# First full version of a GNN layer plus top-2 MoE FFN on 6250 nodes: on-chip edge bucketing, gather/one-hot segment sums, router and experts, with hand-placed semaphores

A Trainium2 kernel in raw Bass, reviewed for correctness before it was run.

## The reference

~~~python
import numpy as np
import jax
import jax.numpy as jnp
def _softmax(x, axis=-1):
    return jax.nn.softmax(x, axis=axis)
def _gelu(x):
    return jax.nn.gelu(x, approximate=True)
def _silu(x):
    return jax.nn.silu(x)
def _sigmoid(x):
    return jax.nn.sigmoid(x)
def _layernorm(x, axis=-1, eps=1e-05):
    m = jnp.mean(x, axis=axis, keepdims=True)
    v = jnp.var(x, axis=axis, keepdims=True)
    return (x - m) / jnp.sqrt(v + eps)
def _scatter_add(tgt, idx, src, axis=0):
    return tgt.at[idx].add(src)
def _segment_sum(src, seg, n):
    return jax.ops.segment_sum(src, seg, n)
kernel_name = 'mk_gnn_ffn_d1_gnn_r8_130099'
def setup_inputs(seed: int=0):
    np.random.seed(seed)
    _w = jnp.asarray
    def _rec_inputs():
        import jax
        import jax.numpy as jnp
        _gk = jax.random.key(seed)
        x = -0.0006008 + 1.001 * jax.random.normal(jax.random.fold_in(_gk, 1), (6250, 256), jnp.float32)
        _s = jax.random.randint(jax.random.fold_in(_gk, 2), (50000,), 0, 6250, jnp.int32)
        _d = jax.random.randint(jax.random.fold_in(_gk, 3), (50000,), 0, 6250, jnp.int32)
        _loop = jnp.arange(6250, dtype=jnp.int32)
        src = jnp.concatenate([_s, _d, _loop])
        dst = jnp.concatenate([_d, _s, _loop])
        _o = jnp.argsort(dst, stable=True)
        src = src[_o]
        dst = dst[_o]
        return (x, src, dst)
    x, src, dst = _rec_inputs()
    def _L0_gnn_setup():
        import jax, jax.numpy as jnp
        import numpy as np
        N_NODES = 1250
        N_EDGES = 20000
        D = 256
        P = 2.0
        key = jax.random.key(seed)
        k1, k2, k3, k4 = jax.random.split(key, 4)
        X = jax.random.normal(k1, (N_NODES, D), dtype=jnp.float32)
        edge_index = jax.random.randint(k2, (2, N_EDGES), 0, N_NODES, dtype=jnp.int64)
        scale = 1.0 / np.sqrt(D)
        W_root = jax.random.normal(k3, (D, D), dtype=jnp.float32) * scale
        W_neigh = jax.random.normal(k4, (D, D), dtype=jnp.float32) * scale
        b = jnp.zeros((D,), dtype=jnp.float32)
        return {'X': X, 'edge_index': edge_index, 'W_root': W_root, 'W_neigh': W_neigh, 'b': b}
    _L0_gnn_all = _L0_gnn_setup()
    _L0_gnn_in = {k: v for k, v in _L0_gnn_all.items() if k in ('W_root', 'W_neigh', 'b')}
    del _L0_gnn_all
    def _L0_ffn_setup():
        import jax, jax.numpy as jnp
        import numpy as np
        E, D, H, TOP_K = (6, 256, 256, 2)
        ROUTER_H = D // 2
        key = jax.random.key(seed)
        ks = jax.random.split(key, 12)
        s = 1.0 / np.sqrt(D)
        sh = 1.0 / np.sqrt(H)
        sr = 1.0 / np.sqrt(ROUTER_H)
        return {'features': jax.random.normal(ks[0], (8, 512, D), dtype=jnp.float32), 'router_w1': jax.random.uniform(ks[1], (D, ROUTER_H), jnp.float32, -s, s), 'router_b1': jnp.zeros((ROUTER_H,), jnp.float32), 'router_w2': jax.random.uniform(ks[2], (ROUTER_H, E), jnp.float32, -sr, sr), 'router_b2': jnp.zeros((E,), jnp.float32), 'expert_w1': jax.random.uniform(ks[3], (E, D, H), jnp.float32, -s, s), 'expert_b1': jnp.zeros((E, H), jnp.float32), 'expert_w2': jax.random.uniform(ks[4], (E, H, H), jnp.float32, -sh, sh), 'expert_b2': jnp.zeros((E, H), jnp.float32), 'expert_w3': jax.random.uniform(ks[5], (E, H, D), jnp.float32, -sh, sh), 'expert_b3': jnp.zeros((E, D), jnp.float32)}
    _L0_ffn_all = _L0_ffn_setup()
    _L0_ffn_in = {k: v for k, v in _L0_ffn_all.items() if k in ('router_w1', 'router_b1', 'router_w2', 'router_b2', 'expert_w1', 'expert_b1', 'expert_w2', 'expert_b2', 'expert_w3', 'expert_b3')}
    del _L0_ffn_all
    return {'x': x, 'src': src, 'dst': dst, 'L0_gnn_W_root': _L0_gnn_in['W_root'], 'L0_gnn_W_neigh': _L0_gnn_in['W_neigh'], 'L0_gnn_b': _L0_gnn_in['b'], 'L0_ffn_router_w1': _L0_ffn_in['router_w1'], 'L0_ffn_router_b1': _L0_ffn_in['router_b1'], 'L0_ffn_router_w2': _L0_ffn_in['router_w2'], 'L0_ffn_router_b2': _L0_ffn_in['router_b2'], 'L0_ffn_expert_w1': _L0_ffn_in['expert_w1'], 'L0_ffn_expert_b1': _L0_ffn_in['expert_b1'], 'L0_ffn_expert_w2': _L0_ffn_in['expert_w2'], 'L0_ffn_expert_b2': _L0_ffn_in['expert_b2'], 'L0_ffn_expert_w3': _L0_ffn_in['expert_w3'], 'L0_ffn_expert_b3': _L0_ffn_in['expert_b3']}
def reference(x, src, dst, L0_gnn_W_root, L0_gnn_W_neigh, L0_gnn_b, L0_ffn_router_w1, L0_ffn_router_b1, L0_ffn_router_w2, L0_ffn_router_b2, L0_ffn_expert_w1, L0_ffn_expert_b1, L0_ffn_expert_w2, L0_ffn_expert_b2, L0_ffn_expert_w3, L0_ffn_expert_b3):
    import jax
    import jax.numpy as jnp
    def _L0_gnn_ref(X, edge_index, W_root, W_neigh, b):
        import jax, jax.numpy as jnp
        import numpy as np
        N_NODES = 1250
        N_EDGES = 20000
        D = 256
        P = 2.0
        n = X.shape[0]
        row, col = (edge_index[0], edge_index[1])
        ones = jnp.ones((row.shape[0],), dtype=X.dtype)
        deg = jax.ops.segment_sum(ones, row, num_segments=n)
        denom = jnp.maximum(deg, 1.0)[:, None]
        neigh_sum = jax.ops.segment_sum(X[col], row, num_segments=n)
        neigh_mean = neigh_sum / denom
        H = jax.nn.relu(X @ W_root + neigh_mean @ W_neigh + b)
        diffs = jnp.abs(H[row] - H[col]) ** P
        gg = jax.ops.segment_sum(diffs, row, num_segments=n) / denom
        return jnp.tanh(gg)
    def _L0_ffn_ref(features, router_w1, router_b1, router_w2, router_b2, expert_w1, expert_b1, expert_w2, expert_b2, expert_w3, expert_b3):
        import jax, jax.numpy as jnp
        import numpy as np
        E, D, H, TOP_K = (6, 256, 256, 2)
        ROUTER_H = D // 2
        rh = jax.nn.relu(features @ router_w1 + router_b1)
        expert_logits = jax.nn.softmax(rh @ router_w2 + router_b2, axis=-1)
        top_w, top_i = jax.lax.top_k(expert_logits, TOP_K)
        routing_weights = jax.nn.softmax(top_w, axis=-1)
        h1 = jax.nn.relu(jnp.einsum('bsd,edh->bseh', features, expert_w1) + expert_b1)
        h2 = jax.nn.relu(jnp.einsum('bseh,ehf->bsef', h1, expert_w2) + expert_b2)
        expert_out = jnp.einsum('bsef,efo->bseo', h2, expert_w3) + expert_b3
        sel = jnp.take_along_axis(expert_out, top_i[:, :, :, None], axis=2)
        combined = jnp.sum(sel * routing_weights[..., None], axis=2)
        return combined
    edge_index = jnp.stack([src, dst])
    x = x + _L0_gnn_ref(_layernorm(x, axis=-1), edge_index, L0_gnn_W_root, L0_gnn_W_neigh, L0_gnn_b)
    x = x + _L0_ffn_ref(_layernorm(x, axis=-1)[None], L0_ffn_router_w1, L0_ffn_router_b1, L0_ffn_router_w2, L0_ffn_router_b2, L0_ffn_expert_w1, L0_ffn_expert_b1, L0_ffn_expert_w2, L0_ffn_expert_b2, L0_ffn_expert_w3, L0_ffn_expert_b3)[0]
    return x
_drawn_inputs = setup_inputs
def setup_inputs(seed=0):
    import zlib
    import numpy as np
    out = dict(_drawn_inputs(seed))
    spreads = {'L0_gnn_b': (0.0, 0.1),
     'L0_ffn_router_b1': (0.0, 0.1),
     'L0_ffn_router_b2': (0.0, 0.1),
     'L0_ffn_expert_b1': (0.0, 0.767),
     'L0_ffn_expert_b2': (0.0, 0.325),
     'L0_ffn_expert_b3': (0.0, 0.1)}
    factors = {}
    for name, (base, spread) in spreads.items():
        noise = np.random.default_rng([zlib.crc32(name.encode()), seed]).standard_normal(out[name].shape)
        drawn = base * np.exp(spread * noise) if base else spread * noise
        out[name] = jnp.asarray(drawn.astype(out[name].dtype))
    for name, factor in factors.items():
        out[name] = (out[name] * factor).astype(out[name].dtype)
    return out
~~~

## The kernel

A first version; none has passed the check yet.

The kernel sorts the 106250 edges on chip into 128-edge tiles that each belong to one 128-node source block, using scans for ranks and an indirect scatter into a DRAM list. Two passes then gather neighbour rows and sum them with one-hot fp32 matmuls into an SBUF accumulator addressed by a register offset. The squared-difference aggregate is expanded into degree, sum and sum-of-squares terms. The node state stays in SBUF through layer norm, router, experts and store, and every dependency is an explicit event on a per-engine or per-DMA semaphore.

~~~python
from contextlib import ExitStack
import concourse.bass as bass
from concourse import mybir
F32 = mybir.dt.float32
F16 = mybir.dt.float16
I32 = mybir.dt.int32
U32 = mybir.dt.uint32
ALU = mybir.AluOpType
ACT = mybir.ActivationFunctionType
AX_X = mybir.AxisListType.X
P = 128
EPS = 1e-5
RING = 6
BANKS = 4
LAG = 2
TOP_PAD = 8
GROUP = 4
class Lane:
    def __init__(self, sem):
        self.sem, self.value = sem, 0
    def add(self, by):
        self.value += by
        return (self, self.value)
class Queue:
    def __init__(self, lane):
        self.steps, self.lane, self.seen = [], lane, {}
    def put(self, issue, after=(), lane=None, by=1):
        waits = []
        for other, value in after:
            if self.seen.get(id(other), 0) < value:
                self.seen[id(other)] = value
                waits.append((other.sem, value))
        lane = lane or self.lane
        self.steps.append((waits, issue, lane.sem, by))
        return lane.add(by)
    def dma(self, lane, out, in_, after=()):
        return self.put(lambda e: e.dma_start(out, in_), after, lane, 16)
    def wait(self, event):
        self.steps.append(([(event[0].sem, event[1])], None, None, 0))
    def run(self, engine):
        for waits, issue, sem, by in self.steps:
            for other, value in waits:
                engine.wait_ge(other, value)
            if issue is not None:
                issue(engine).then_inc(sem, by)
def gnn_moe_kernel(nc, x, src, dst, w_root, w_neigh, b_gnn, rw1, rb1, rw2, rb2,
                   ew1, eb1, ew2, eb2, ew3, eb3, out):
    N, D = x.shape
    E = src.shape[0]
    NE, _, HID = ew1.shape
    RH = rw1.shape[1]
    KD = D // P
    KH = HID // P
    NB = -(-N // P)
    LAST = N - (NB - 1) * P
    FULL, TAIL = divmod(E, P)
    T = FULL + (TAIL > 0)
    NT = (E + NB * (P - 1)) // P
    TJ = -(-NT // P)
    W1 = D + 2
    W2 = 2 * D
    CODE = 256
    with ExitStack() as ctx:
        def sb(name, shape, dt=F32):
            return ctx.enter_context(nc.sbuf_tensor(name, shape, dt))
        def lane(name):
            return Lane(ctx.enter_context(nc.semaphore(name)))
        xn_table = nc.dram_tensor("xn_table", [NB * P, D], F32, kind="Internal").ap()
        h_table = nc.dram_tensor("h_table", [NB * P, D], F32, kind="Internal").ap()
        edge_list = nc.dram_tensor("edge_list", [P * NT, 1], F32, kind="Internal").ap()
        block_of = nc.dram_tensor("block_of", [1, P * TJ], I32, kind="Internal").ap()
        node = sb("node", [P, NB, D])
        big = sb("big", [P, NB * W2])
        rank = big[:, 0:NB * T // 2 + 1].bitcast(F16)[:, 0:NB * T].rearrange("p (b t) -> p b t", b=NB)
        acc = big[:, :]
        xnT = big[:, 0:NB * D].rearrange("p (b k m) -> p b k m", b=NB, k=KD)
        spare = big[:, NB * D:]
        edges = sb("edges", [P, 4 * T])
        src_i = edges[:, 0:T].bitcast(I32)
        dst_i = edges[:, T:2 * T].bitcast(I32)
        code = edges[:, 2 * T:3 * T]
        place = edges[:, 3 * T:4 * T]
        scratch = big[:, NB * T // 2 + 1:]
        bucket_i = scratch[:, 0:T].bitcast(I32)
        bucket_h = scratch[:, T:2 * T].bitcast(F16)[:, 0:T]
        hot_h = [scratch[:, (2 + i) * T:(3 + i) * T].bitcast(F16)[:, 0:T] for i in range(2)]
        term = scratch[:, 4 * T:5 * T]
        work = sb("work", [P, RING * W2])
        rows = work[:, :].rearrange("p (r w) -> p r w", r=RING)
        hot = sb("hot", [P, RING, P])
        iota = sb("iota", [P, P])
        ident = sb("ident", [P, P])
        below = sb("below", [P, P])
        ones = sb("ones", [P, P])
        idx = sb("idx", [P, NT], U32)
        local = sb("local", [P, NT])
        totals = sb("totals", [P, NB])
        base = sb("base", [P, NB])
        small = sb("small", [P, 8, NB])
        small_i = sb("small_i", [P, 2, NB], I32)
        seg = sb("seg", [P, TJ])
        seg_k = sb("seg_k", [P, TJ])
        seg_i = sb("seg_i", [P, TJ], I32)
        offs = sb("offs", [1, P * TJ], I32)
        stats = sb("stats", [P, NB, 6])
        mv = sb("mv", [P, NB, 2])
        rstd = sb("rstd", [P, NB])
        nsc = sb("nsc", [P, 3, NB])
        deg = sb("deg", [P, NB])
        rden = sb("rden", [P, NB])
        wg = sb("wg", [P, 2 * KD, D])
        bg = sb("bg", [1, D])
        tmp = sb("tmp", [P, 2, 2 * D])
        lhs = sb("lhs", [P, 2, 2 * KD * P])
        ps = [ctx.enter_context(nc.psum_tensor(f"ps{i}", [P, 512], F32)) for i in range(8)]
        pe, dve, act, pool, sp = (Queue(lane(f"s_{n}")) for n in ("pe", "dve", "act", "pool", "sp"))
        m_src = dve.put(lambda e: e.memset(src_i[:, FULL:T], NB * P))
        m_dst = dve.put(lambda e: e.memset(dst_i[:, FULL:T], 0))
        l_edges = lane("l_edges")
        for t, a in ((src_i, src), (dst_i, dst)):
            got_edges = sp.dma(l_edges, t[:, 0:FULL], a[0:P * FULL].rearrange("(p t) -> p t", p=P))
            if TAIL:
                got_edges = sp.dma(l_edges, t[0:TAIL, FULL:T], a[P * FULL:E].rearrange("(p t) -> p t", t=1),
                                   after=[m_src, m_dst])
        z_node = dve.put(lambda e: e.memset(node[:, NB - 1, :], 0.0))
        l_x = lane("l_x")
        sp.dma(l_x, node[:, 0:NB - 1, :], x[0:(NB - 1) * P, :].rearrange("(b p) d -> p b d", p=P))
        got_x = sp.dma(l_x, node[0:LAST, NB - 1, :], x[(NB - 1) * P:N, :], after=[z_node])
        l_w = lane("l_w")
        sp.dma(l_w, wg[:, 0:KD, :], w_root.rearrange("(k p) n -> p k n", p=P))
        sp.dma(l_w, wg[:, KD:2 * KD, :], w_neigh.rearrange("(k p) n -> p k n", p=P))
        got_wg = sp.dma(l_w, bg[:, :], b_gnn.rearrange("(a n) -> a n", a=1))
        c_iota = pool.put(lambda e: e.iota(iota[:, :], [[1, P]], base=0, channel_multiplier=0,
                                           allow_small_or_imprecise_dtypes=True))
        c_segk = pool.put(lambda e: e.iota(seg_k[:, :], [[1, TJ]], base=0, channel_multiplier=TJ,
                                           allow_small_or_imprecise_dtypes=True))
        c_ones = pool.put(lambda e: e.memset(ones[:, :], 1.0))
        c_zero = pool.put(lambda e: e.memset(local[:, :], 0.0))
        z_id = pool.put(lambda e: e.memset(ident[:, :], 0.0))
        c_id = pool.put(lambda e: e.affine_select(out=ident[:, :], in_=ident[:, :], compare_op=ALU.not_equal,
                                                  fill=1.0, base=0, pattern=[[-1, P]], channel_multiplier=1),
                        after=[z_id])
        c_below = pool.put(lambda e: e.affine_select(out=below[:, :], in_=ones[:, :], compare_op=ALU.is_ge,
                                                     fill=0.0, base=-1, pattern=[[1, P]],
                                                     channel_multiplier=-1), after=[c_ones])
        l_zero = lane("l_zero")
        list_rows = edge_list.rearrange("(p k) a -> p (k a)", p=P)
        list_zeroed = sp.dma(l_zero, list_rows, local[:, :], after=[c_zero])
        v_bi = dve.put(lambda e: e.tensor_scalar(bucket_i, src_i, 7, None, ALU.logical_shift_right),
                       after=[got_edges])
        v_bh = dve.put(lambda e: e.tensor_copy(bucket_h, bucket_i), after=[v_bi])
        v_loc = dve.put(lambda e: e.tensor_scalar(bucket_i, src_i, P - 1, None, ALU.bitwise_and), after=[v_bh])
        v_code = dve.put(lambda e: e.scalar_tensor_tensor(code, dst_i, float(CODE), bucket_i, ALU.mult, ALU.add),
                         after=[v_loc])
        v_code = dve.put(lambda e: e.tensor_scalar(code, code, 1.0, None, ALU.add), after=[v_code])
        v_hot = {}
        v_scan = {}
        for b in range(NB):
            v_hot[b] = dve.put(lambda e, b=b: e.tensor_scalar(hot_h[b % 2], bucket_h, float(b), None, ALU.is_equal),
                               after=[v_bh] + ([v_scan[b - 2]] if b >= 2 else []))
            v_scan[b] = dve.put(lambda e, b=b: e.tensor_tensor_scan(rank[:, b, :], hot_h[b % 2], hot_h[b % 2],
                                                                    0.0, ALU.add, ALU.bypass),
                                after=[v_hot[b]])
        v_tot = dve.put(lambda e: e.tensor_copy(totals[:, :], rank[:, :, T - 1]), after=[v_scan[NB - 1]])
        pe.put(lambda e: e.matmul(ps[0][:, 0:NB], below[:, :], totals[:, :], start=True, stop=True),
               after=[v_tot, c_below])
        t_tot = pe.put(lambda e: e.matmul(ps[1][:, 0:NB], ones[:, :], totals[:, :], start=True, stop=True))
        cnt, nt_f, end_f, start_f = (small[:, i, :] for i in range(4))
        v = dve.put(lambda e: e.tensor_scalar(cnt, ps[1][:, 0:NB], float(P - 1), None, ALU.add), after=[t_tot])
        v = dve.put(lambda e: e.tensor_copy(small_i[:, 0, :], cnt), after=[v])
        v = dve.put(lambda e: e.tensor_scalar(small_i[:, 1, :], small_i[:, 0, :], 7, None, ALU.logical_shift_right),
                    after=[v])
        v = dve.put(lambda e: e.tensor_copy(nt_f, small_i[:, 1, :]), after=[v])
        v_end = dve.put(lambda e: e.tensor_tensor_scan(end_f, nt_f, nt_f, 0.0, ALU.add, ALU.bypass), after=[v])
        v = dve.put(lambda e: e.tensor_tensor(start_f, end_f, nt_f, ALU.subtract), after=[v_end])
        v = dve.put(lambda e: e.tensor_scalar(start_f, start_f, float(P), -1.0, ALU.mult, ALU.add), after=[v])
        v_base = dve.put(lambda e: e.tensor_tensor(base[:, :], ps[0][:, 0:NB], start_f, ALU.add), after=[v])
        v_place = v_base
        for b in range(NB):
            v_h = dve.put(lambda e, b=b: e.tensor_scalar(hot_h[b % 2], bucket_h, float(b), None, ALU.is_equal),
                          after=[v_scan[NB - 1]])
            if b == 0:
                v_place = dve.put(lambda e: e.scalar_tensor_tensor(place, rank[:, 0, :], base[:, 0:1], hot_h[0],
                                                                   ALU.add, ALU.mult), after=[v_h, v_base])
                continue
            v_t = dve.put(lambda e, b=b: e.scalar_tensor_tensor(term, rank[:, b, :], base[:, b:b + 1], hot_h[b % 2],
                                                                ALU.add, ALU.mult), after=[v_h, v_place])
            v_place = dve.put(lambda e: e.tensor_tensor(place, place, term, ALU.add), after=[v_t])
        place_i = bucket_i
        part_i = scratch[:, 2 * T:3 * T].bitcast(I32)
        v = dve.put(lambda e: e.tensor_copy(place_i, place), after=[v_place])
        v = dve.put(lambda e: e.tensor_scalar(part_i, place_i, P - 1, None, ALU.bitwise_and), after=[v])
        v = dve.put(lambda e: e.tensor_scalar(place_i, place_i, 7, None, ALU.logical_shift_right), after=[v])
        addr = edges[:, 0:T].bitcast(U32)
        v_addr = dve.put(lambda e: e.scalar_tensor_tensor(addr, part_i, float(NT), place_i, ALU.mult, ALU.add),
                         after=[v])
        assert TJ * NB <= 4 * D and 5 * T <= NB * (W2 - T // 2) - NB
        seen = tmp[:, :, :].rearrange("p a n -> p (a n)")[:, 0:TJ * NB].rearrange("p (j b) -> p j b", b=NB)
        v = dve.put(lambda e: e.tensor_tensor(seen, end_f.unsqueeze(1).to_broadcast([P, TJ, NB]),
                                              seg_k[:, :].unsqueeze(2).to_broadcast([P, TJ, NB]), ALU.is_le),
                    after=[v_end, c_segk])
        v = dve.put(lambda e: e.tensor_reduce(seg[:, :], seen, AX_X, ALU.add), after=[v])
        v = dve.put(lambda e: e.tensor_scalar(seg[:, :], seg[:, :], float(NB - 1), None, ALU.min), after=[v])
        v_seg = dve.put(lambda e: e.tensor_scalar(seg_i[:, :], seg[:, :], float(W2), None, ALU.mult), after=[v])
        l_seg = lane("l_seg")
        seg_out = sp.dma(l_seg, block_of.rearrange("a (p j) -> p (a j)", p=P), seg_i[:, :], after=[v_seg])
        got_offs = sp.dma(l_seg, offs[:, :], block_of, after=[seg_out])
        l_scatter = lane("l_scatter")
        for t in range(T):
            n = P if t < FULL else TAIL
            scattered = pool.put(lambda e, t=t, n=n: e.indirect_dma_start(
                out=edge_list, out_offset=bass.IndirectOffsetOnAxis(ap=addr[0:n, t:t + 1], axis=0),
                in_=code[0:n, t:t + 1], in_offset=None), after=[v_addr, list_zeroed], lane=l_scatter, by=16)
        def layer_norm_scales(stat_events):
            var, root, quot = nsc[:, 0, :], nsc[:, 1, :], nsc[:, 2, :]
            v0 = dve.put(lambda e: e.tensor_scalar(var, mv[:, :, 1], EPS, None, ALU.add), after=stat_events)
            a0 = act.put(lambda e: e.activation(root, var, ACT.Sqrt), after=[v0])
            v1 = dve.put(lambda e: e.reciprocal(quot, root), after=[a0])
            v1 = dve.put(lambda e: e.tensor_tensor(quot, quot, var, ALU.mult), after=[v1])
            v1 = dve.put(lambda e: e.tensor_tensor(root, root, quot, ALU.add), after=[v1])
            v1 = dve.put(lambda e: e.tensor_scalar(root, root, 0.5, None, ALU.mult), after=[v1])
            return dve.put(lambda e: e.reciprocal(rstd[:, :], root), after=[v1])
        stat = [dve.put(lambda e, b=b: e.bn_stats(stats[:, b, :], node[:, b, :]), after=[got_x]) for b in range(NB)]
        v = [dve.put(lambda e, b=b: e.bn_aggr(mv[:, b, :], stats[:, b, :]), after=[stat[b]]) for b in range(NB)]
        v_rstd = layer_norm_scales(v)
        l_tab = lane("l_tab")
        CH = 7
        for b in range(NB):
            v_xn = dve.put(lambda e, b=b: e.tensor_scalar(node[:, b, :], node[:, b, :], mv[:, b, 0:1], rstd[:, b:b + 1],
                                                          ALU.subtract, ALU.mult), after=[v_rstd])
            if b % CH == CH - 1 or b == NB - 1:
                b0 = b - b % CH
                xn_written = sp.dma(l_tab, xn_table[b0 * P:(b + 1) * P, :].rearrange("(b p) d -> p b d", p=P),
                                    node[:, b0:b + 1, :], after=[v_xn])
        l_list = lane("l_list")
        coded = edges[:, 0:NT]
        listed = sp.dma(l_list, coded, list_rows, after=[scattered])
        ci = edges[:, NT:2 * NT].bitcast(I32)
        cl = edges[:, 2 * NT:3 * NT].bitcast(I32)
        v = dve.put(lambda e: e.tensor_copy(ci, coded), after=[listed, v_place])
        dve.put(lambda e: e.tensor_scalar(cl, ci, CODE - 1, None, ALU.bitwise_and), after=[v])
        v_idx = dve.put(lambda e: e.tensor_scalar(idx[:, :], ci.bitcast(U32), 8, None, ALU.logical_shift_right))
        v_local = dve.put(lambda e: e.tensor_scalar(local[:, :], cl, -1.0, None, ALU.add), after=[v_idx])
        l_row = [lane(f"l_row{i}") for i in range(RING)]
        def edge_pass(table, table_written, width, first, square):
            ready = dve.put(lambda e: e.memset(acc, 0.0), after=first + [scattered])
            hot_at, got, squared, summed, added = {}, {}, {}, {}, {}
            def add(k):
                def issue(e):
                    off = e.value_load(offs[0:1, k:k + 1], min_val=0, max_val=(NB - 1) * W2)
                    block = acc[:, bass.ds(off, width)]
                    return e.tensor_tensor(block, ps[k % BANKS][:, 0:width], block, ALU.add)
                added[k] = dve.put(issue, after=[summed[k], added.get(k - 1, ready), got_offs])
            for k in range(NT + LAG):
                if k < NT:
                    free = [summed[k - RING]] if k >= RING else list(first)
                    got[k] = pool.put(lambda e, k=k: e.indirect_dma_start(
                        out=rows[:, k % RING, 0:D], out_offset=None, in_=table,
                        in_offset=bass.IndirectOffsetOnAxis(ap=idx[:, k:k + 1], axis=0)),
                        after=[v_idx, table_written] + free, lane=l_row[k % RING], by=16)
                    hot_at[k] = dve.put(lambda e, k=k: e.tensor_scalar(
                        hot[:, k % RING, :], iota[:, :], local[:, k:k + 1], None, ALU.is_equal),
                        after=[v_local, c_iota] + free)
                    need = [got[k], hot_at[k]]
                    if square:
                        squared[k] = act.put(lambda e, k=k: e.activation(
                            rows[:, k % RING, D:W2], rows[:, k % RING, 0:D], ACT.Square),
                            after=[got[k]] + free)
                        need.append(squared[k])
                    need += [added[k - BANKS]] if k >= BANKS else list(first)
                    summed[k] = pe.put(lambda e, k=k: e.matmul(
                        ps[k % BANKS][:, 0:width], hot[:, k % RING, :], rows[:, k % RING, 0:width],
                        start=True, stop=True), after=need)
                if k >= LAG:
                    add(k - LAG)
            return added[NT - 1]
        v_one = dve.put(lambda e: e.memset(rows[:, :, D:W1], 1.0), after=[v_addr, v_local])
        sums1 = edge_pass(xn_table, xn_written, W1, [v_one], False)
        by_block = acc.rearrange("p (b w) -> p b w", w=W2)
        v_deg = dve.put(lambda e: e.tensor_copy(deg[:, :], by_block[:, :, D]), after=[sums1])
        v = dve.put(lambda e: e.tensor_scalar(rden[:, :], deg[:, :], 1.0, None, ALU.max), after=[v_deg])
        v_rden = dve.put(lambda e: e.reciprocal(rden[:, :], rden[:, :]), after=[v])
        turned, moved, prod, h_at, h_written = {}, {}, {}, {}, None
        for b in range(NB):
            v_mean = dve.put(lambda e, b=b: e.tensor_scalar(tmp[:, b % 2, 0:D], by_block[:, b, 0:D], rden[:, b:b + 1],
                                                            None, ALU.mult),
                             after=[v_rden] + ([turned[b - 2]] if b >= 2 else []))
            for j in range(2 * KD):
                a = node[:, b, j * P:(j + 1) * P] if j < KD else tmp[:, b % 2, (j - KD) * P:(j - KD + 1) * P]
                turned[b] = pe.put(lambda e, b=b, j=j, a=a: e.transpose(ps[4 + b % 2][:, j * P:(j + 1) * P], a,
                                                                        ident[:, :]),
                                   after=[v_mean, c_id] + ([moved[b - 2]] if b >= 2 else []))
            moved[b] = act.put(lambda e, b=b: e.activation(lhs[:, b % 2, :], ps[4 + b % 2][:, :], ACT.Copy),
                               after=[turned[b]] + ([prod[b - 2]] if b >= 2 else []))
            for j in range(2 * KD):
                pe.put(lambda e, b=b, j=j: e.matmul(ps[6 + b % 2][:, 0:D], lhs[:, b % 2, j * P:(j + 1) * P],
                                                    wg[:, j, :], start=(j == 0), stop=False),
                       after=[moved[b], got_wg] + ([h_at[b - 2]] if b >= 2 else []))
            prod[b] = pe.put(lambda e, b=b: e.matmul(ps[6 + b % 2][:, 0:D], ones[0:1, :], bg[:, :],
                                                     start=False, stop=True))
            h_at[b] = dve.put(lambda e, b=b: e.tensor_scalar(node[:, b, :], ps[6 + b % 2][:, 0:D], 0.0, None, ALU.max),
                              after=[prod[b]])
            if b % CH == CH - 1 or b == NB - 1:
                b0 = b - b % CH
                h_written = sp.dma(l_tab, h_table[b0 * P:(b + 1) * P, :].rearrange("(b p) d -> p b d", p=P),
                                   node[:, b0:b + 1, :], after=[h_at[b], xn_written])
        sums2 = edge_pass(h_table, h_written, W2, [h_at[NB - 1], prod[NB - 1], turned[NB - 1]], True)
        sq = acc.rearrange("p (b w) -> p b w", w=W2)
        l_xr = [lane("l_xr0"), lane("l_xr1")]
        XG = RING
        xr = work[:, :].rearrange("p (h r d) -> p h r d", h=2, r=XG)
        used = {}
        x1_at, tanh_at = {}, {}
        for b in range(NB):
            g, r = divmod(b, XG)
            if r == 0:
                nb = min(XG, NB - b)
                full = min(nb, NB - 1 - b)
                wait_for = [sums2] + ([used[g - 2]] if g >= 2 else [])
                if full:
                    got = sp.dma(l_xr[g % 2], xr[:, g % 2, 0:full, :],
                                 x[b * P:(b + full) * P, :].rearrange("(b p) d -> p b d", p=P), after=wait_for)
                if full < nb:
                    zr = dve.put(lambda e, g=g, full=full: e.memset(xr[:, g % 2, full, :], 0.0), after=wait_for)
                    got = sp.dma(l_xr[g % 2], xr[0:LAST, g % 2, full, :], x[(NB - 1) * P:N, :], after=[zr])
            hd, t1 = tmp[:, b % 2, 0:D], tmp[:, b % 2, D:2 * D]
            a_hd = act.put(lambda e, b=b, hd=hd: e.activation(hd, node[:, b, :], ACT.Copy, scale=deg[:, b:b + 1]),
                           after=[sums2, h_at[NB - 1]] + ([x1_at[b - 2]] if b >= 2 else []))
            v = dve.put(lambda e, b=b, hd=hd, t1=t1: e.scalar_tensor_tensor(t1, sq[:, b, 0:D], -2.0, hd, ALU.mult, ALU.add),
                        after=[a_hd])
            v = dve.put(lambda e, b=b, t1=t1: e.tensor_tensor(t1, t1, node[:, b, :], ALU.mult), after=[v])
            v = dve.put(lambda e, b=b, t1=t1: e.tensor_tensor(t1, t1, sq[:, b, D:W2], ALU.add), after=[v])
            tanh_at[b] = act.put(lambda e, b=b, hd=hd, t1=t1: e.activation(hd, t1, ACT.Tanh, scale=rden[:, b:b + 1]),
                                 after=[v])
            x1_at[b] = dve.put(lambda e, b=b, g=g, r=r, hd=hd: e.tensor_tensor(node[:, b, :], hd, xr[:, g % 2, r, :],
                                                                              ALU.add), after=[tanh_at[b], got])
            used[g] = x1_at[b]
            stat[b] = dve.put(lambda e, b=b: e.bn_stats(stats[:, b, :], node[:, b, :]), after=[x1_at[b]])
        free = spare
        at = 0
        def carve(shape):
            nonlocal at
            n = 1
            for s in shape:
                n *= s
            got = free[:, at:at + n]
            at += n
            return got
        e1 = carve([NE, KD, HID]).rearrange("p (e k n) -> p e k n", e=NE, k=KD)
        e2 = carve([NE, KH, HID]).rearrange("p (e k n) -> p e k n", e=NE, k=KH)
        e3 = carve([NE, KH, D]).rearrange("p (e k n) -> p e k n", e=NE, k=KH)
        r1 = carve([KD, RH]).rearrange("p (k n) -> p k n", k=KD)
        r2 = carve([NE])
        NBR = 2 * NE * KH + 1
        bias_rows = carve([P])[0:NBR, :]
        bias_cols = carve([NBR])
        b1 = bias_cols[:, 0:NE * KH].rearrange("p (e k) -> p e k", e=NE)
        b2 = bias_cols[:, NE * KH:2 * NE * KH].rearrange("p (e k) -> p e k", e=NE)
        br1 = bias_cols[:, 2 * NE * KH:NBR]
        logits = carve([NB, TOP_PAD]).rearrange("p (b n) -> p b n", b=NB)
        top = carve([NB, TOP_PAD]).rearrange("p (b n) -> p b n", b=NB)
        top_i = carve([NB, TOP_PAD]).rearrange("p (b n) -> p b n", b=NB)
        gate = carve([NB, TOP_PAD]).rearrange("p (b n) -> p b n", b=NB)
        pick = carve([NB, TOP_PAD]).rearrange("p (b n) -> p b n", b=NB)
        row_b2 = carve([NE])[0:1, :]
        row_b3 = carve([D])[0:NE, :]
        gateT = carve([GROUP * P])
        assert at <= NB * (W2 - D)
        h1 = edges[:, 0:KH * GROUP * P].rearrange("p (k m) -> p k m", k=KH)
        h2 = edges[:, KH * GROUP * P:2 * KH * GROUP * P].rearrange("p (k m) -> p k m", k=KH)
        done1 = x1_at[NB - 1]
        l_ew = lane("l_ew")
        for k_out, a in ((e1, ew1), (e2, ew2), (e3, ew3)):
            sp.dma(l_ew, k_out, a.rearrange("e (k p) n -> p e k n", p=P), after=[done1])
        sp.dma(l_ew, r1, rw1.rearrange("(k p) n -> p k n", p=P))
        sp.dma(l_ew, r2, rw2)
        sp.dma(l_ew, bias_rows[0:NE * KH, :], eb1.rearrange("e (k p) -> (e k) p", p=P))
        sp.dma(l_ew, bias_rows[NE * KH:2 * NE * KH, :], eb2.rearrange("e (k p) -> (e k) p", p=P))
        sp.dma(l_ew, bias_rows[2 * NE * KH:NBR, :], rb1.rearrange("(a n) -> a n", a=1))
        sp.dma(l_ew, row_b2, rb2.rearrange("(a n) -> a n", a=1))
        got_ew = sp.dma(l_ew, row_b3, eb3)
        t_bias = pe.put(lambda e: e.transpose(ps[7][:, 0:NBR], bias_rows, ident[0:NBR, 0:NBR]),
                        after=[got_ew, h_at[NB - 1]])
        got_bias = act.put(lambda e: e.activation(bias_cols, ps[7][:, 0:NBR], ACT.Copy), after=[t_bias])
        v_lpad = dve.put(lambda e: e.memset(logits, -1e30), after=[done1])
        v = [dve.put(lambda e, b=b: e.bn_aggr(mv[:, b, :], stats[:, b, :]), after=[stat[b]]) for b in range(NB)]
        v_rstd = layer_norm_scales(v)
        turned2, moved2, rh_ps, rh_at, log_at, log_ps = {}, {}, {}, {}, {}, {}
        groups = [range(g, min(g + GROUP, NB)) for g in range(0, NB, GROUP)]
        for g, blocks in enumerate(groups):
            b0, n = blocks[0], len(blocks)
            for b in blocks:
                v_xn = dve.put(lambda e, b=b: e.tensor_scalar(tmp[:, b % 2, 0:D], node[:, b, :], mv[:, b, 0:1],
                                                              rstd[:, b:b + 1], ALU.subtract, ALU.mult),
                               after=[v_rstd, done1] + ([turned2[b - 2]] if b >= 2 else []))
                for k in range(KD):
                    turned2[b] = pe.put(lambda e, b=b, k=k: e.transpose(ps[b % 2][:, k * P:(k + 1) * P],
                                                                       tmp[:, b % 2, k * P:(k + 1) * P], ident[:, :]),
                                        after=[v_xn] + ([moved2[b - 2]] if b >= 2 else [sums2]))
                moved2[b] = act.put(lambda e, b=b: e.activation(xnT[:, b, :, :].rearrange("p k m -> p (k m)"),
                                                                ps[b % 2][:, 0:D], ACT.Copy),
                                    after=[turned2[b], done1])
            for k in range(KD):
                rh_ps[g] = pe.put(lambda e, k=k, b0=b0, n=n, g=g: e.matmul(
                    ps[2 + g % 2][:, 0:n * P], r1[:, k, :], xnT[:, b0:b0 + n, k, :],
                    start=(k == 0), stop=(k == KD - 1)),
                    after=[moved2[blocks[-1]], got_ew] + ([rh_at[g - 2]] if g >= 2 else [sums2]))
            rh_at[g] = act.put(lambda e, g=g, n=n: e.activation(lhs[:, g % 2, 0:n * P], ps[2 + g % 2][:, 0:n * P],
                                                                ACT.Relu, bias=br1),
                               after=[rh_ps[g], prod[NB - 1], got_bias] + ([log_ps[g - 2]] if g >= 2 else []))
            for i in range(n):
                pe.put(lambda e, g=g, i=i: e.matmul(ps[4 + g % 2][:, i * TOP_PAD:i * TOP_PAD + NE],
                                                    lhs[:, g % 2, i * P:(i + 1) * P], r2, start=True, stop=False),
                       after=[rh_at[g]] + ([log_at[g - 2]] if g >= 2 else [h_at[NB - 1], moved[NB - 1]]))
                log_ps[g] = pe.put(lambda e, g=g, i=i: e.matmul(ps[4 + g % 2][:, i * TOP_PAD:i * TOP_PAD + NE],
                                                                ones[0:1, :], row_b2, start=False, stop=True))
            log_at[g] = dve.put(lambda e, g=g, b0=b0, n=n: e.tensor_copy(
                logits[:, b0:b0 + n, 0:NE],
                ps[4 + g % 2][:, 0:n * TOP_PAD].rearrange("p (i m) -> p i m", m=TOP_PAD)[:, :, 0:NE]),
                after=[log_ps[g], v_lpad])
        top_iu = top_i.bitcast(U32)
        v_top = {}
        for b in range(NB):
            v_top[b] = dve.put(lambda e, b=b: e.max(top[:, b, :], logits[:, b, :]), after=[log_at[len(groups) - 1]])
        for b in range(NB):
            v_ti = dve.put(lambda e, b=b: e.max_index(top_iu[:, b, :], top[:, b, :], logits[:, b, :]), after=[v_top[b]])
        maxi = top[:, :, 0:1].to_broadcast([P, NB, TOP_PAD])
        v = dve.put(lambda e: e.tensor_tensor(pick, logits, maxi, ALU.subtract), after=[v_ti])
        a_e = act.put(lambda e: e.activation(pick, pick, ACT.Exp), after=[v])
        s_sum, s_p1, s_p2, s_w1, s_w2, s_d, s_i1, s_i2 = (small[:, i, :] for i in range(8))
        v = dve.put(lambda e: e.tensor_reduce(s_sum, pick[:, :, 0:NE], AX_X, ALU.add), after=[a_e])
        v_p1 = dve.put(lambda e: e.reciprocal(s_p1, s_sum), after=[v])
        v = dve.put(lambda e: e.tensor_tensor(s_d, top[:, :, 1], top[:, :, 0], ALU.subtract))
        a_e = act.put(lambda e: e.activation(s_p2, s_d, ACT.Exp), after=[v])
        v = dve.put(lambda e: e.tensor_tensor(s_p2, s_p2, s_p1, ALU.mult), after=[a_e, v_p1])
        v = dve.put(lambda e: e.tensor_tensor(s_d, s_p2, s_p1, ALU.subtract), after=[v])
        a_e = act.put(lambda e: e.activation(s_w2, s_d, ACT.Exp), after=[v])
        v = dve.put(lambda e: e.tensor_scalar(s_w1, s_w2, 1.0, None, ALU.add), after=[a_e])
        v = dve.put(lambda e: e.reciprocal(s_w1, s_w1), after=[v])
        v = dve.put(lambda e: e.tensor_tensor(s_w2, s_w2, s_w1, ALU.mult), after=[v])
        dve.put(lambda e: e.tensor_copy(s_i1, top_iu[:, :, 0]))
        v = dve.put(lambda e: e.tensor_copy(s_i2, top_iu[:, :, 1]))
        wide = [P, NB, TOP_PAD]
        numbers = iota[:, 0:TOP_PAD].unsqueeze(1).to_broadcast(wide)
        dve.put(lambda e: e.tensor_tensor(gate, numbers, s_i1.unsqueeze(2).to_broadcast(wide), ALU.is_equal), after=[v])
        v = dve.put(lambda e: e.tensor_tensor(pick, numbers, s_i2.unsqueeze(2).to_broadcast(wide), ALU.is_equal))
        dve.put(lambda e: e.tensor_tensor(gate, gate, s_w1.unsqueeze(2).to_broadcast(wide), ALU.mult), after=[v])
        v = dve.put(lambda e: e.tensor_tensor(pick, pick, s_w2.unsqueeze(2).to_broadcast(wide), ALU.mult))
        v_gate = dve.put(lambda e: e.tensor_tensor(gate, gate, pick, ALU.add), after=[v])
        l_out = lane("l_out")
        h1_ps, h1_at, h2_ps, h2_at, y_ps, y_at = {}, {}, {}, {}, {}, {}
        gt_at = {}
        bias_read = None
        router_read = [log_at[len(groups) - 1], rh_at[len(groups) - 1], moved2[NB - 1]]
        n_y = 0
        y_last = {}
        for g, blocks in enumerate(groups):
            b0, n = blocks[0], len(blocks)
            for ex in range(NE):
                s = (g, ex)
                prev = (g, ex - 1) if ex else (g - 1, NE - 1)
                for m in range(KH):
                    for k in range(KD):
                        h1_ps[s, m] = pe.put(lambda e, m=m, k=k, ex=ex, b0=b0, n=n: e.matmul(
                            ps[m][:, 0:n * P], e1[:, ex, k, m * P:(m + 1) * P], xnT[:, b0:b0 + n, k, :],
                            start=(k == 0), stop=(k == KD - 1)),
                            after=[h1_at[prev, m]] if (prev, m) in h1_at else router_read)
                    fr = [h2_ps[prev, KH - 1]] if (prev, KH - 1) in h2_ps else [v_local, scattered]
                    h1_at[s, m] = act.put(lambda e, m=m, ex=ex, n=n: e.activation(
                        h1[:, m, 0:n * P], ps[m][:, 0:n * P], ACT.Relu, bias=b1[:, ex, m:m + 1]),
                        after=[h1_ps[s, m]] + fr)
                for m in range(KH):
                    for k in range(KH):
                        h2_ps[s, m] = pe.put(lambda e, m=m, k=k, ex=ex, n=n: e.matmul(
                            ps[2 + m][:, 0:n * P], e2[:, ex, k, m * P:(m + 1) * P], h1[:, k, 0:n * P],
                            start=(k == 0), stop=(k == KH - 1)),
                            after=[h1_at[s, k]] + ([h2_at[prev, m]] if (prev, m) in h2_at else router_read))
                    fr = [y_last[prev]] if prev in y_last else [v_local, scattered]
                    h2_at[s, m] = act.put(lambda e, m=m, ex=ex, n=n: e.activation(
                        h2[:, m, 0:n * P], ps[2 + m][:, 0:n * P], ACT.Relu, bias=b2[:, ex, m:m + 1]),
                        after=[h2_ps[s, m]] + fr)
                for i, b in enumerate(blocks):
                    bank = 4 + n_y % 3
                    for k in range(KH):
                        y = pe.put(lambda e, i=i, k=k, ex=ex, bank=bank: e.matmul(
                            ps[bank][:, 0:D], h2[:, k, i * P:(i + 1) * P], e3[:, ex, k, :],
                            start=(k == 0), stop=(k == KH - 1)),
                            after=[h2_at[s, k]] + ([y_at[n_y - 3]] if n_y >= 3 else router_read))
                    y_last[s] = y
                    y_at[n_y] = dve.put(lambda e, b=b, ex=ex, bank=bank: e.scalar_tensor_tensor(
                        node[:, b, :], ps[bank][:, 0:D], gate[:, b, ex:ex + 1], node[:, b, :], ALU.mult, ALU.add),
                        after=[y, v_gate] + ([y_at[n_y - n]] if n_y >= n else []))
                    n_y += 1
            for i, b in enumerate(blocks):
                t = pe.put(lambda e, i=i, b=b: e.transpose(ps[7][0:NE, i * P:(i + 1) * P], gate[:, b, 0:NE],
                                                           ident[:, :]),
                           after=[v_gate] + ([bias_read] if bias_read else []))
            gt_at[g] = act.put(lambda e, n=n: e.activation(gateT[0:NE, 0:n * P], ps[7][0:NE, 0:n * P], ACT.Copy),
                               after=[t])
            for i, b in enumerate(blocks):
                bank = 4 + n_y % 3
                y = pe.put(lambda e, i=i, bank=bank: e.matmul(ps[bank][:, 0:D], gateT[0:NE, i * P:(i + 1) * P],
                                                              row_b3, start=True, stop=True),
                           after=[gt_at[g], y_at[n_y - 3]])
                bias_read = y
                y_at[n_y] = dve.put(lambda e, b=b, bank=bank: e.tensor_tensor(
                    node[:, b, :], ps[bank][:, 0:D], node[:, b, :], ALU.add), after=[y, y_at[n_y - n]])
                n_y += 1
            full = n if blocks[-1] < NB - 1 else n - 1
            if full:
                stored = sp.dma(l_out, out[b0 * P:(b0 + full) * P, :].rearrange("(b p) d -> p b d", p=P),
                                node[:, b0:b0 + full, :], after=[y_at[n_y - 1]])
            if full < n:
                stored = sp.dma(l_out, out[(NB - 1) * P:N, :], node[0:LAST, NB - 1, :], after=[y_at[n_y - 1]])
        for done in (stored, h_written, seg_out, list_zeroed, scattered):
            sp.wait(done)
        block = ctx.enter_context(nc.Block())
        @block.sync
        def _(e):
            sp.run(e)
        @block.tensor
        def _(e):
            pe.run(e)
        @block.vector
        def _(e):
            dve.run(e)
        @block.scalar
        def _(e):
            act.run(e)
        @block.gpsimd
        def _(e):
            pool.run(e)
_INS = ["x", "src", "dst", "L0_gnn_W_root", "L0_gnn_W_neigh", "L0_gnn_b", "L0_ffn_router_w1", "L0_ffn_router_b1",
        "L0_ffn_router_w2", "L0_ffn_router_b2", "L0_ffn_expert_w1", "L0_ffn_expert_b1", "L0_ffn_expert_w2",
        "L0_ffn_expert_b2", "L0_ffn_expert_w3", "L0_ffn_expert_b3"]
def kernel(**inputs):
    import numpy as np
    import concourse.bacc as bacc
    from concourse.bass_utils import run_bass_kernel_spmd
    nc = bacc.Bacc("TRN2", target_bir_lowering=False, num_devices=1)
    arrays, args = {}, []
    for name in _INS:
        a = np.ascontiguousarray(inputs[name])
        arrays[f"in_{name}"] = a
        args.append(nc.dram_tensor(f"in_{name}", a.shape, mybir.dt.from_np(a.dtype), kind="ExternalInput").ap())
    args.append(nc.dram_tensor("result", arrays["in_x"].shape, F32, kind="ExternalOutput").ap())
    gnn_moe_kernel(nc, *args)
    done = run_bass_kernel_spmd(nc, [arrays], core_ids=[0])
    return done.results[0]["result"]
~~~

## The check

The check is the build for the chip, then a run in the instruction-level simulator with its race detector on. The run must end, and the outputs must be finite and agree with the reference within bounds. The ways it can end:

A. it passes
B. a data race: two accesses to the same memory (SBUF, PSUM or DRAM) that nothing orders, a PSUM bank conflict among them
C. a semaphore race: a wait that different increments can meet, or an increment or clear that is not ordered with a wait and can change what the wait sees
D. deadlock or hang: instructions wait on each other for ever, whether the build finds the cycle, the simulator stops, or the run times out
E. NaN or inf turns up in an output or on the way
F. wrong values: finite, but they differ from the reference by more than the check allows
G. a read of memory that was never written or still holds another tile's data, or an access out of bounds
H. the build refuses the kernel: no space, an operand or instruction that the hardware rules do not allow, or a check of the builder such as low-precision accumulation
I. the chip stops the program with an error

## The review, before the run

Sizes: NB=49, LAST=106, FULL=830, TAIL=10, T=831, NT=878, TJ=7.

**Space.** The SBUF tensors sum to 210332 B per partition. The Trainium skill's SBUF page leaves about 208 KiB, which is 212992 B, so this fits narrowly. Eight [128,512] fp32 PSUM tensors fill exactly eight banks. `scratch` has 4728 columns against 5T=4155, and the carves reach 12365 of 12544.

**Bucketing.**
- `below` keeps k<m, so ps[0] is an exclusive prefix over partitions.
- `place` = 128·start + prefix + rank − 1. The sum of ceil(count/128) is at most 878, so `addr` ≤ 112383.
- `code` ≤ 1599872 < 2^24, and ranks ≤ 831 are exact in fp16.
- Only TAIL partitions of the last column are scattered. Empty slots stay 0, so `local` is −1 and no one-hot column matches.
- Offsets reach 24576, and adding 512 gives 25088, the width of `big`.

**Reuse of `edges` and `big`.** `coded`, `ci` and `cl` overlay src, dst, code and place. `listed` waits `scattered`, the pool waited `v_addr`, and the DVE waits `listed`. The `acc` memset follows `v_one`, which waits `v_addr` and `v_local`. `xnT` and the expert weights wait `done1`, after the last read of `sq`.

**Edge-pass ring.** Gather k waits `summed[k - RING]`. The matmul waits `got[k]`, `hot_at[k]`, `squared[k]` and `added[k - BANKS]`. DVE order is hot(k), add(k−2), while PE k needs only add(k−4), so there is no cycle. Each `l_row` lane has one DMA in flight. Pass 2 starts behind `h_at[NB - 1]`, which covers all pass 1 slots and banks.

**In-place accumulation.** `added[k]` waits `added[k-1]`, and `got_offs` is waited before `value_load`.

**Semaphore counts.** Shared lanes are waited at their full total: l_edges 64, l_x 32, l_w 48, l_scatter 831·16=13296, l_ew 160. `l_tab` is waited at 112; the h stores wait for that value before they add to it, up to 224. `l_xr` group g+2 waits `used[g]`.

**PSUM.**
- First node loop: `moved[b-2]` guards banks 4–5 and `h_at[b-2]` guards banks 6–7.
- Router: banks rotate behind `moved2`, `rh_at` and `log_at` two trips back. The logit groups in one bank open and close in sequence, so a later `start=True` clears bits only after the earlier sum is complete.
- Experts: `y` rotates banks 4–6 behind `y_at[n_y - 3]`. In bank 7, the gate transposes wait `bias_read`, whose matmul waited `gt_at`. For group 0, PE has already waited an ACT event later than `got_bias`.

**Same-engine hazards.** The DVE puts `v_idx`, `s_d`, and the `pick` multiply have no `after`, but each follows an instruction that already waited on a late enough tick. `hot_h` reuse in the place loop is closed by `v_t` waiting `v_place`. ACT reads of `bias_cols` follow `rh_at`, which waits `got_bias`.

**Uninitialised data.** The last node block is zeroed before its partial load. Both tables are written for all 6272 rows, and `edge_list` is zeroed before the scatter. The ones columns survive pass 1 because gathers write only `0:D`. Logit padding is −1e30, giving exp 0.

**Numerics.** deg·H² − 2H·S + S2 cancels terms of order 100, leaving roughly 1e-6 after `rden`. Sqrt gets a Newton step. A near-tie between second and third expert could flip a row, with an expected count well below one. The double softmax matches: p1=1/sum, then w2=e^(p2−p1)/(1+e^(p2−p1)).

**Tail.** The last group has n=1, so `full` is 0 and only 106 rows are stored.

**Least trust.** The 831 scatters into `edge_list` run unordered among themselves. Their rows are disjoint by construction, so this is safe if the detector uses real addresses. A detector that charges each scatter with the whole tensor would report a race. Next come builder rules: fp16 scan output, a 3-D `rhs` against a 2-D PSUM output, and the tight SBUF.

Chances: A 58%, B 12%, C 3%, D 3%, E 2%, F 7%, G 3%, H 11%, I 1%.

Forecast: A

## The result

The version passed the check.

## Why

The run passed. It shows that the build accepted the kernel, the race detector reported nothing, the program ended and the values agreed. Why each place holds is read from the code, and the slips below were not run.

**No wait cycle.** Every `after` list holds events already returned by an earlier `put`, and each engine runs its steps in that order. Waits therefore point only backwards in code order, on all five queues. Python enforces this: with `LAG = 4`, `added[k - BANKS]` would be looked up before it was stored, a KeyError at build time.

**Edge ring.**
- Gather k writes slot k % 6 after `free = [summed[k - RING]]`. That matmul had itself waited for `got`, `hot_at` and, in pass 2, `squared`, so all users of the slot are covered.
- PSUM bank k % 4 is covered by `need += [added[k - BANKS]]`.
- Each slot has its own lane, `l_row[k % RING]`, so 16 more on it can only mean that slot's gather. With one lane for the ring, nothing shown would tell which of several gathers had landed.

**Accumulator.** `added[k]` waits for `added.get(k - 1, ready)`. Neighbouring tiles often share a block, so dropping this would leave successive read-modify-writes of the same columns ordered by no semaphore.

**Scatter.** `place` gives each real edge its own row, 128·start + prefix + rank − 1, with at most 878 tiles. The 831 scatters are unordered among themselves but touch disjoint rows. `listed` waits for the full 13296 before it overwrites `addr`. Scattering all 128 rows of the last column would send 118 padding entries to row 0, over a real edge.

**Overlays in `edges`.** `cl` and `v_idx` both follow `ci`, and `local` waits for `v_idx`, a later tick than `cl`. Waiting only for `ci` would leave the read of `cl` unordered.

**`node` overwritten in place.**
- `h_at` overwrites rows that the `xn_table` stores read, and `x1_at` overwrites rows that the `h_table` stores read. Neither line waits for a store.
- The order comes through the passes. Gathers wait for `table_written`, 112 and then 224 on `l_tab`, and `sums1` and `sums2` follow all gathers.
- If all the gathers waited for less than the last store, this chain would no longer order the table read or this reuse.

**Logits.** Each block's `start=True` matmul is followed at once by its bias matmul. The PSUM page of the Trainium skill says a starting matmul clears the written bits of the whole bank in the quadrants it writes. Issuing all `r2` matmuls first and all bias matmuls afterwards would make the earlier blocks' bias overwrite their product.

**Bank 7.** The first gate transposes do not name `got_bias`. PE had already waited for the last `rh_at`, and ACT reaches that count only after `got_bias`.

**Space.** The tensors sum to 210332 bytes against about 212992. `RING = 8` would add 5120 and overshoot.

**Not settled.** The result does not show how much numerical margin remained, how close the second and third router logits came, or whether other inputs pass. It does not show whether the detector compares the scatters' real row addresses or treats such accesses in some other way. It does not isolate which of the waits are needed.

## On a chip

The ScalarE page of the Trainium skill says the activation results are table fits, with `exp` measured up to 165 ULP off; here they enter in the gate weights and tanh. Nothing shown settles the chip's rounding in the fp32 one-hot sums, whose expansion deg·H² − 2H·S + S2 cancels large terms. No run on a chip is shown.

## The review in hindsight

The forecast was right. Its main support was carrying the counts through most of the shared lanes, such as 112 then 224 on `l_tab` and 13296 on `l_scatter`, and following the overlays of `edges` and `big` to the last reader.

The place given least trust, the unordered scatters, was argued correctly from disjoint rows, and the review rightly made it depend on how the detector sees addresses.

There are three real gaps. "so there is no cycle" was argued only for the edge ring, while the backward-only `after` lists settle it for the whole program. The reuse of `node` under the table stores was not examined, although neither overwrite waits for a store directly. The phrase "expected count well below one" for router near-ties came with no calculation, and the pass does not supply one.

## What to carry to other kernels

In a kernel with hand-placed semaphores, check first whether each wait can name only an event already issued; if so, and each engine runs its steps in that same order, the waits alone form no cycle, though an instruction or DMA that never completes can still hang the run. For a buffer overwritten without a direct wait on its last reader, write out the chain that orders the two, as with `node` under the table stores. Give each in-flight ring slot its own DMA lane, or wait for the total of everything issued so far on a shared lane and hold later DMAs on it back until that total is reached. When several accumulation groups that each begin with `start=True` share a PSUM bank and quadrant, finish each before the next one starts.
